# Causal masking of the diagonal score blocks in layer 1's attention, moved from TensorE to GpSimd after the exponential

A Trainium2 kernel in raw Bass, reviewed for correctness before it was run.

## The reference

~~~python
import numpy as np
import jax
import jax.numpy as jnp
def _softmax(x, axis=-1):
    return jax.nn.softmax(x, axis=axis)
def _gelu(x):
    return jax.nn.gelu(x, approximate=True)
def _silu(x):
    return jax.nn.silu(x)
def _sigmoid(x):
    return jax.nn.sigmoid(x)
def _layernorm(x, axis=-1, eps=1e-05):
    m = jnp.mean(x, axis=axis, keepdims=True)
    v = jnp.var(x, axis=axis, keepdims=True)
    return (x - m) / jnp.sqrt(v + eps)
def _scatter_add(tgt, idx, src, axis=0):
    return tgt.at[idx].add(src)
def _segment_sum(src, seg, n):
    return jax.ops.segment_sum(src, seg, n)
kernel_name = 'mk_prb_d2_jaxref_r4_4eaf77'
def setup_inputs(seed: int=0):
    np.random.seed(seed)
    _w = jnp.asarray
    def _L0_attn_setup():
        import jax, jax.numpy as jnp
        import numpy as np
        NUM_HEADS = 16
        key = jax.random.key(seed)
        k1, k2, k3 = jax.random.split(key, 3)
        B, D, N = (2, 512, 256)
        x = jax.random.normal(k1, (B, D, N), dtype=jnp.float32)
        W_qkv = jax.random.normal(k2, (N, 3 * N), dtype=jnp.float32) * (1.0 / np.sqrt(N))
        b_qkv = jax.random.normal(k3, (3 * N,), dtype=jnp.float32) * 0.01
        return {'x': x, 'W_qkv': W_qkv, 'b_qkv': b_qkv}
    _L0_attn_in = _L0_attn_setup()
    def _L0_ffn_setup():
        import jax, jax.numpy as jnp
        import numpy as np
        E, D, F = (8, 256, 1024)
        B, S = (4, 512)
        def _layernorm(x, g, b, eps=1e-05):
            mu = jnp.mean(x, axis=-1, keepdims=True)
            var = jnp.var(x, axis=-1, keepdims=True)
            return (x - mu) * jax.lax.rsqrt(var + eps) * g + b
        key = jax.random.key(seed)
        ks = jax.random.split(key, 5)
        return {'input_features': jax.random.normal(ks[0], (B, S, D), jnp.float32), 'centroids': jax.random.normal(ks[1], (E, D), jnp.float32) * 0.1, 'ln_g': jnp.ones((E, D), jnp.float32), 'ln_b': jnp.zeros((E, D), jnp.float32), 'w1': jax.random.normal(ks[2], (E, F, D), jnp.float32) * (1.0 / np.sqrt(D).astype(np.float32)), 'b1': jnp.zeros((E, F), jnp.float32), 'w2': jax.random.normal(ks[3], (E, D, F), jnp.float32) * (1.0 / np.sqrt(F).astype(np.float32)), 'b2': jnp.zeros((E, D), jnp.float32)}
    _L0_ffn_in = _L0_ffn_setup()
    def _L1_attn_setup():
        import jax, jax.numpy as jnp
        import numpy as np
        import math
        D_MODEL = 256
        NUM_HEADS = 16
        HEAD_DIM = D_MODEL // NUM_HEADS
        B, S = (2, 512)
        def _causal_attn(q, k, v):
            scale = 1.0 / math.sqrt(q.shape[-1])
            scores = jnp.einsum('bthd,bshd->bhts', q, k) * scale
            t = q.shape[1]
            mask = jnp.tril(jnp.ones((t, t), dtype=bool))
            scores = jnp.where(mask, scores, -jnp.inf)
            attn = jax.nn.softmax(scores, axis=-1)
            return jnp.einsum('bhts,bshd->bthd', attn, v)
        key = jax.random.key(seed)
        ks = jax.random.split(key, 7)
        sc = 0.02
        return {'x': jax.random.normal(ks[0], (B, S, D_MODEL), dtype=jnp.float32), 'Wqkv_w': jax.random.normal(ks[1], (3 * D_MODEL, D_MODEL), dtype=jnp.float32) * sc, 'Wqkv_b': jnp.zeros((3 * D_MODEL,), dtype=jnp.float32), 'conv_w': jax.random.normal(ks[2], (D_MODEL, D_MODEL, 3), dtype=jnp.float32) * sc, 'conv_b': jnp.zeros((D_MODEL,), dtype=jnp.float32), 'out_w': jax.random.normal(ks[3], (D_MODEL, D_MODEL), dtype=jnp.float32) * sc, 'out_b': jnp.zeros((D_MODEL,), dtype=jnp.float32)}
    _L1_attn_in = _L1_attn_setup()
    def _L1_ffn_setup():
        import jax, jax.numpy as jnp
        import numpy as np
        D_MODEL, D_FF, RANK = (256, 1024, 64)
        B, S = (4, 1024)
        key = jax.random.key(seed)
        ks = jax.random.split(key, 7)
        return {'x': jax.random.normal(ks[0], (B, S, D_MODEL), dtype=jnp.float32), 'U1': jax.random.normal(ks[1], (D_MODEL, RANK), dtype=jnp.float32) * 0.02, 'V1': jax.random.normal(ks[2], (RANK, D_FF), dtype=jnp.float32) * 0.02, 'b1': jnp.zeros((D_FF,), dtype=jnp.float32), 'U2': jax.random.normal(ks[3], (D_FF, RANK), dtype=jnp.float32) * 0.02, 'V2': jax.random.normal(ks[4], (RANK, D_MODEL), dtype=jnp.float32) * 0.02, 'b2': jnp.zeros((D_MODEL,), dtype=jnp.float32)}
    _L1_ffn_in = _L1_ffn_setup()
    _d = {'L0_attn_x': _L0_attn_in['x'], 'L0_attn_W_qkv': _L0_attn_in['W_qkv'], 'L0_attn_b_qkv': _L0_attn_in['b_qkv'], 'L0_ffn_centroids': _L0_ffn_in['centroids'], 'L0_ffn_ln_g': _L0_ffn_in['ln_g'], 'L0_ffn_ln_b': _L0_ffn_in['ln_b'], 'L0_ffn_w1': _L0_ffn_in['w1'], 'L0_ffn_b1': _L0_ffn_in['b1'], 'L0_ffn_w2': _L0_ffn_in['w2'], 'L0_ffn_b2': _L0_ffn_in['b2'], 'L1_attn_Wqkv_w': _L1_attn_in['Wqkv_w'], 'L1_attn_Wqkv_b': _L1_attn_in['Wqkv_b'], 'L1_attn_conv_w': _L1_attn_in['conv_w'], 'L1_attn_conv_b': _L1_attn_in['conv_b'], 'L1_attn_out_w': _L1_attn_in['out_w'], 'L1_attn_out_b': _L1_attn_in['out_b'], 'L1_ffn_U1': _L1_ffn_in['U1'], 'L1_ffn_V1': _L1_ffn_in['V1'], 'L1_ffn_b1': _L1_ffn_in['b1'], 'L1_ffn_U2': _L1_ffn_in['U2'], 'L1_ffn_V2': _L1_ffn_in['V2'], 'L1_ffn_b2': _L1_ffn_in['b2']}
    _x0 = _d['L0_attn_x']
    _d['L0_attn_x'] = jax.random.normal(jax.random.fold_in(jax.random.key(seed), 1), (8, 512, 256), dtype=_x0.dtype)
    del _x0
    return _d
def reference(L0_attn_x, L0_attn_W_qkv, L0_attn_b_qkv, L0_ffn_centroids, L0_ffn_ln_g, L0_ffn_ln_b, L0_ffn_w1, L0_ffn_b1, L0_ffn_w2, L0_ffn_b2, L1_attn_Wqkv_w, L1_attn_Wqkv_b, L1_attn_conv_w, L1_attn_conv_b, L1_attn_out_w, L1_attn_out_b, L1_ffn_U1, L1_ffn_V1, L1_ffn_b1, L1_ffn_U2, L1_ffn_V2, L1_ffn_b2):
    def _L0_attn_ref(x, W_qkv, b_qkv):
        import jax, jax.numpy as jnp
        import numpy as np
        NUM_HEADS = 16
        B, D, N = x.shape
        H = NUM_HEADS
        p = N // H
        qkv = (x @ W_qkv + b_qkv).reshape(B, D, 3, H, p).transpose(2, 0, 3, 1, 4)
        q, k, v = (qkv[0], qkv[1], qkv[2])
        scores = jax.nn.softmax(jnp.einsum('bhip,bhjp->bhij', q, k), axis=-1)
        out = jnp.einsum('bhij,bhjp->bhip', scores, v)
        return out.reshape(B, D, N)
    def _L0_ffn_ref(input_features, centroids, ln_g, ln_b, w1, b1, w2, b2):
        import jax, jax.numpy as jnp
        import numpy as np
        E, D, F = (8, 256, 1024)
        B, S = (4, 512)
        def _layernorm(x, g, b, eps=1e-05):
            mu = jnp.mean(x, axis=-1, keepdims=True)
            var = jnp.var(x, axis=-1, keepdims=True)
            return (x - mu) * jax.lax.rsqrt(var + eps) * g + b
        Bf, Sf, Df = input_features.shape
        x = input_features.reshape(-1, Df)
        aff = x @ centroids.T
        assign = jnp.argmax(aff, axis=1)
        order = jnp.argsort(assign)
        xs = x[order]
        es = assign[order]
        alpha = jax.nn.sigmoid(jnp.take_along_axis(aff[order], es[:, None], axis=1))
        nE = centroids.shape[0]
        y = jnp.zeros_like(xs)
        for e in range(nE):
            h = _layernorm(xs, ln_g[e], ln_b[e])
            h = jax.nn.relu(h @ w1[e].T + b1[e])
            ye = xs + h @ w2[e].T + b2[e]
            y = y + jnp.where((es == e)[:, None], ye, 0.0)
        out_sorted = alpha * y + (1.0 - alpha) * xs
        inv = jnp.argsort(order)
        return out_sorted[inv].reshape(Bf, Sf, Df)
    def _L1_attn_ref(x, Wqkv_w, Wqkv_b, conv_w, conv_b, out_w, out_b):
        import jax, jax.numpy as jnp
        import numpy as np
        import math
        D_MODEL = 256
        NUM_HEADS = 16
        HEAD_DIM = D_MODEL // NUM_HEADS
        B, S = (2, 512)
        def _causal_attn(q, k, v):
            scale = 1.0 / math.sqrt(q.shape[-1])
            scores = jnp.einsum('bthd,bshd->bhts', q, k) * scale
            t = q.shape[1]
            mask = jnp.tril(jnp.ones((t, t), dtype=bool))
            scores = jnp.where(mask, scores, -jnp.inf)
            attn = jax.nn.softmax(scores, axis=-1)
            return jnp.einsum('bhts,bshd->bthd', attn, v)
        b, s, d = x.shape
        qkv = x @ Wqkv_w.T + Wqkv_b
        qkv = qkv.reshape(b, s, 3, NUM_HEADS, HEAD_DIM)
        q, k, v = (qkv[:, :, 0], qkv[:, :, 1], qkv[:, :, 2])
        ctx = _causal_attn(q, k, v)
        ctx_c = ctx.reshape(b, s, d).transpose(0, 2, 1)
        conv_out = jax.lax.conv_general_dilated(ctx_c, conv_w, window_strides=(1,), padding=[(1, 1)], dimension_numbers=('NCH', 'OIH', 'NCH')) + conv_b[None, :, None]
        q2 = conv_out.transpose(0, 2, 1).reshape(b, s, NUM_HEADS, HEAD_DIM)
        ctx2 = _causal_attn(q2, k, v)
        out = ctx2.reshape(b, s, d) @ out_w.T + out_b
        return out
    def _L1_ffn_ref(x, U1, V1, b1, U2, V2, b2):
        import jax, jax.numpy as jnp
        import numpy as np
        D_MODEL, D_FF, RANK = (256, 1024, 64)
        B, S = (4, 1024)
        P = jnp.einsum('bsd,dr->bsr', x, U1)
        H = jax.nn.gelu(jnp.einsum('bsr,rf->bsf', P, V1) + b1)
        Q = jnp.einsum('bsf,fr->bsr', H, U2)
        return jnp.einsum('bsr,rd->bsd', Q, V2) + b2
    x = L0_attn_x
    xn = _layernorm(x, axis=-1)
    x = x + _L0_attn_ref(xn, L0_attn_W_qkv, L0_attn_b_qkv) + _L0_ffn_ref(xn, L0_ffn_centroids, L0_ffn_ln_g, L0_ffn_ln_b, L0_ffn_w1, L0_ffn_b1, L0_ffn_w2, L0_ffn_b2)
    xn = _layernorm(x, axis=-1)
    x = x + _L1_attn_ref(xn, L1_attn_Wqkv_w, L1_attn_Wqkv_b, L1_attn_conv_w, L1_attn_conv_b, L1_attn_out_w, L1_attn_out_b) + _L1_ffn_ref(xn, L1_ffn_U1, L1_ffn_V1, L1_ffn_b1, L1_ffn_U2, L1_ffn_V2, L1_ffn_b2)
    return x
_drawn_inputs = setup_inputs
def setup_inputs(seed=0):
    import zlib
    import numpy as np
    out = dict(_drawn_inputs(seed))
    spreads = {'L0_ffn_ln_g': (1.0, 0.2),
     'L0_ffn_ln_b': (0.0, 0.281),
     'L0_ffn_b1': (0.0, 0.277),
     'L0_ffn_b2': (0.0, 0.1),
     'L1_attn_Wqkv_b': (0.0, 0.558),
     'L1_attn_conv_b': (0.0, 0.8),
     'L1_attn_out_b': (0.0, 0.8),
     'L1_ffn_b1': (0.0, 0.8),
     'L1_ffn_b2': (0.0, 0.8)}
    factors = {'L0_attn_b_qkv': 7.923,
     'L1_attn_Wqkv_w': 8.0,
     'L1_attn_conv_w': 8.0,
     'L1_attn_out_w': 3.492,
     'L1_ffn_U1': 8.0,
     'L1_ffn_V1': 8.0,
     'L1_ffn_U2': 8.0,
     'L1_ffn_V2': 8.0}
    for name, (base, spread) in spreads.items():
        noise = np.random.default_rng([zlib.crc32(name.encode()), seed]).standard_normal(out[name].shape)
        drawn = base * np.exp(spread * noise) if base else spread * noise
        out[name] = jnp.asarray(drawn.astype(out[name].dtype))
    for name, factor in factors.items():
        out[name] = (out[name] * factor).astype(out[name].dtype)
    return out
~~~

## The kernel before

This version passed the check below.

Parts that the change does not touch are left out, as marked.

~~~python
import concourse.bass as bass
from concourse import mybir
from contextlib import ExitStack
F32 = mybir.dt.float32
BF = mybir.dt.bfloat16
I32 = mybir.dt.int32
U32 = mybir.dt.uint32
ALU = mybir.AluOpType
ACT = mybir.ActivationFunctionType
AX = mybir.AxisListType
NB = 8
NT = 32
NE = 8
TM = 39
EPS = 1e-5
NEG = -(2.0 ** 127)
ONES = 1.0 + 0x3F80 * 2.0 ** -23
DOWN = dict(base=0, pattern=[[-1, 128]], channel_multiplier=1)
QP, KP = (0, 0, 0, 1, 1, 2), (0, 1, 2, 0, 1, 0)
class Waits:
    def __init__(self, engine):
        self.engine = engine
# ... lines 23 to 45 left out
NUM = {(u.kind, u.b, u.c): u.n for u in UNITS0 + UNITS1}
QK = {}
# ... lines 48 to 50 left out
VN = {}
# ... lines 52 to 54 left out
BEFORE_K = {}
# ... lines 56 to 71 left out
GROUPS = ((0,), (1, 2, 3), (4, 5, 6, 7))
GROUP = {_b: _i for _i, _g in enumerate(GROUPS) for _b in _g}
FIRST = LAYER1 + 23
def s1_bank(k):
    return k % 2 if k < LAYER1 else 2 + (k - LAYER1) % 2 if k < FIRST else (k - FIRST) % 3
def exps_of(u, kb):
    return (4, 4, 2, 1)[kb] if u.causal else 4
def exps_before(u, g, kb):
    before = 512 + 22 * (u.n - 16) if u.causal else 32 * u.n
    return before + sum(exps_of(u, k % 4) for k in range(4 * g + kb))
TOPS = {}
# ... lines 83 to 208 left out
class Memory:
    def __init__(self, nc, ctx):
        def sb(name, shape, dt=F32):
            return ctx.enter_context(nc.sbuf_tensor("t_" + name, shape, dt))
        def ps(name):
            return ctx.enter_context(nc.psum_tensor("p_" + name, [128, 512], F32))
# ... lines 215 to 217 left out
        R3 = sb("R3", [128, 1632])
        r2b = R2[:, :].bitcast(BF)
        self.QA = [r2b[:, i * 4096:(i + 1) * 4096].rearrange("p (h n) -> p h n", h=8) for i in (4, 0, 2)]
        self.KA = [r2b[:, i * 4096:(i + 1) * 4096].rearrange("p (h n) -> p h n", h=8) for i in (5, 1, 3)]
# ... lines 222 to 231 left out
        self.S1 = [ps(f"S1{i}") for i in range(3)]
        self.S2 = [ps(f"S2{i}") for i in range(2)]
        self.PV = ps("PV")
        self.MB = [ps("Ma"), ps("Mb"), self.S1[2]]
        self.S1.append(self.MB[0])
        self.ident = sb("ident", [128, 128])
        self.WQ = sb("WQ", [128, 2, 768])
        self.BQK = sb("BQK", [128, 4])
        self.BV = sb("BV", [128, 256])
        self.CT = sb("CT", [128, 2, NE])
        self.GB = sb("GB", [128, NE, 4])
        self.mv = sb("mv", [128, NT, 2])
        self.rs = sb("rs", [128, NT])
        self.rs2 = sb("rs2", [128, NT])
        self.nt = sb("nt_", [128, NT])
        self.nu = sb("nu_", [128, NT])
        self.nw = sb("nw_", [128, NT])
        self.rsa, self.rsb = sb("rsa", [128, NT]), sb("rsb", [128, NT])
        self.bsa, self.bsb = sb("bsa", [128, NT]), sb("bsb", [128, NT])
        NM = sb("NM", [128, 3080])
        self.maskq = NM[:, 0:256].bitcast(BF)
        self.identb, self.maskk = NM[:, 256:320].bitcast(BF), NM[:, 320:384].bitcast(BF)
        self.xn = [NM[:, i * 1024:(i + 1) * 1024].rearrange("p (k n) -> p k n", k=4) for i in range(2)]
        self.cT = NM[:, 2048:3076].rearrange("p (c n) -> p c n", c=2)
        self.xTb = sb("xTb", [128, 2, 512])
        self.xT0[0] = self.xTb
        self.AF = sb("AF", [128, NT, NE])
        self.spl = sb("spl", [128, 2, 3, 512], BF)
        self.rr = sb("rr", [128, 512])
        self.mx = sb("mx", [128, 2, 16])
        self.msp = sb("msp", [16, 3, 128], BF)
        self.mrr = sb("mrr", [16, 128])
        self.O = sb("O", [128, 512])
        self.OW = R3[:, 0:512].rearrange("p (c n) -> p c n", c=2)
        self.rc = sb("rc", [128, 4, 4])
        self.rc0 = sb("rc0", [128, 16])
        self.on = sb("on", [128, 256])
        self.on0 = self.on[:, :].rearrange("p (r d) -> p r d", r=16)
        self.sts = sb("sts", [128, NT, 6])
        self.h0b = self.xn0
        self.ks = nc.dram_tensor("ks", (16, 128, 3, 512), BF).ap()
        self.h0d = nc.dram_tensor("h0d", (4096, 256), F32).ap()
        self.ysd = nc.dram_tensor("ysd", (TM * 128, 256), F32).ap()
        self.xTd = nc.dram_tensor("xTd", (NB, 128, 2, 512), F32).ap()
        self.hTd = nc.dram_tensor("hTd", (TM, 128, 2, 128), F32).ap()
        def room(i):
            return NM[:, i * 256:(i + 1) * 256].rearrange("p (t e) -> p t e", e=NE)
        self.bt, self.bh = R1[0:72, 0:256], R1[0:72, 256:512].bitcast(BF)[:, 0:256]
        self.br, self.bm = R1[0:72, 512:768], R1[0:72, 768:1024].bitcast(BF)[:, 0:256]
        self.B2 = sb("B2", [72, 256], BF)
        self.own = sb("own", [72, TM], BF)
        self.pid, self.pidf = sb("pid", [128, 1], I32), sb("pidf", [128, 1])
        self.B1T = sb("B1T", [128, NE, 8])
        self.tri, self.onesf = NM[:, 2048:2176], NM[:, 2176:2304]
        self.io8 = sb("io8", [128, NE])
        self.ioT = sb("ioT", [128, TM])
        self.pf = sb("pf", [128, 1])
        self.aT = [NM[0:8, i * 512:i * 512 + 512] for i in range(2)]
        self.io128 = NM[:, 2920:3048]
        nmb = NM[:, :].bitcast(BF)
        self.hot = [nmb[:, 4816 + i * 512:5328 + i * 512].rearrange("p (t n) -> p t n", t=4) for i in range(2)]
        self.col = nmb[:, 0:NT * 2 * TM].rearrange("p (t n) -> p t n", t=NT)
        self.sums, self.toks = NM[:, 1248:1248 + 2 * TM], NM[:, 1328:1328 + TM]
        self.amax = NM[:, 2344:2376]
        self.alpha = sb("alpha", [128, NT])
        self.eq, self.oh, self.wi = room(0), room(1), room(2)
        self.tt = [room(3), room(4)]
        self.tot = room(5)
        self.emin = NM[:, 1848:1880]
        self.te = [NM[:, 2376:2384], NM[:, 2384:2392]]
        self.tl = NM[:, 2392:2400]
        self.tli = NM[:, 2400:2408].bitcast(I32)
        self.slotf = NM[:, 1880:1912]
        self.sloti = sb("sloti", [128, NT], I32)
        self.lo7 = NM[:, 1976:2008].bitcast(I32)
        self.hi7 = NM[:, 2008:2040].bitcast(I32)
        self.lof = NM[:, 1912:1944]
        self.hif = NM[:, 1944:1976]
        self.tcm = NM[:, 1536:1536 + TM * NE].rearrange("p (t e) -> p t e", e=NE)
        self.texf = NM[:, 2304:2304 + TM]
        self.texp = sb("texp", [128, TM], I32)
        self.gidx = sb("gidx", [128, TM], I32)
        self.hs = [NM[:, i * 256:(i + 1) * 256] for i in range(2)]
        self.hT = [NM[:, i * 256:256 + i * 256].rearrange("p (c n) -> p c n", c=2) for i in (2, 3, 0, 1)]
        self.AA = [NM[:, 1024 + i * 512:1536 + i * 512] for i in range(2)]
        self.AT = NM[:, 2048:2560].rearrange("p (k n) -> p k n", k=4)
        self.Y = [NM[:, 2560 + i * 256:2816 + i * 256] for i in range(2)]
        r2c = R2[:, :].bitcast(BF)
        self.gy = [R1[:, 14080 + i * 256:14336 + i * 256] for i in range(8)]
        self.CW = R1[:, 12544:14080].rearrange("p (a n) -> p a n", a=6)
# ... lines 322 to 341 left out
        self.P1 = [[R2[:, 12288 + 512 * j:12800 + 512 * j] for j in range(4)],
                   [R2[:, 14336 + 384 * j:14720 + 384 * j] for j in range(4)],
                   [(R2[:, 15872:16384], R3[:, 512:1024])[j // 2][:, 256 * (j % 2):256 * (j % 2) + 256] for j in range(4)],
                   [R3[:, 1024 + 128 * j:1152 + 128 * j] for j in range(4)]]
        self.P1X = [[p.rearrange("p (j n) -> p j n", j=1) for p in self.P1[0]],
                    [p.rearrange("p (j n) -> p j n", j=1) for p in self.P1[1]],
                    [R2[:, 15872:16384].rearrange("p (j n) -> p j n", j=2),
# ... lines 349 to 354 left out
class Signals:
    def __init__(self, nc, ctx):
        def sem(name):
            return ctx.enter_context(nc.semaphore(name))
        self.consts = sem("consts")
        self.tri, self.masks = sem("tri"), sem("masks")
        self.att_ready = sem("att_ready")
        self.d_x = [sem(f"d_x{b}") for b in range(NB)]
        self.d_w, self.d_w1, self.d_w2 = sem("d_w"), sem("d_w1"), sem("d_w2")
        self.d_b, self.d_b1 = sem("d_b"), sem("d_b1")
        self.d_l0, self.d_l1, self.d_l2 = sem("d_l0"), sem("d_l1"), sem("d_l2")
        self.seed0, self.rstd0 = [sem("seed00"), sem("seed01")], [sem("rstd00"), sem("rstd01")]
        self.nu0 = sem("nu0")
        self.xn_done = sem("xn_done")
        self.d_xT, self.d_xl = [None] + [sem(f"d_xT{b}") for b in range(1, NB)], sem("d_xl")
        self.h0_done, self.d_h0 = sem("h0_done"), [sem(f"d_h0{b}") for b in range(NB)]
        self.xT_mm, self.xT_done = sem("xT_mm"), sem("xT_done")
        self.x_base = sem("x_base")
        self.af_mm, self.aT_done, self.aT_mm, self.af_done = sem("af_mm"), sem("aT_done"), sem("aT_mm"), sem("af_done")
        self.qk_mm, self.hi_done, self.rr_done = sem("qk_mm"), sem("hi_done"), sem("rr_done")
        self.lo_done = sem("lo_done")
        self.d_ks = sem("d_ks")
        self.d_f = [[sem(f"d_f{z}{i}") for i in range(3)] for z in range(2)]
        self.v_mm, self.v_done = sem("v_mm"), sem("v_done")
        self.s1_mm, self.s1_read = sem("s1_mm"), sem("s1_read")
        self.msp_done = sem("msp_done")
        self.d_mq = [[sem(f"d_mq{i}{g}") for g in range(2)] for i in range(3)]
        self.s2_mm, self.s2_exp = sem("s2_mm"), sem("s2_exp")
        self.pv_mm, self.pv_read = sem("pv_mm"), sem("pv_read")
        self.on_done, self.x_add = sem("on_done"), sem("x_add")
        self.amax, self.alpha_exp = sem("amax"), sem("alpha_exp")
        self.onehot, self.count_mm = sem("onehot"), sem("count_mm")
        self.counts = sem("counts")
        self.slot, self.tex, self.idx = sem("slot"), sem("tex"), sem("idx")
        self.parted = sem("parted")
        self.col_done = sem("col_done")
        self.hot_done, self.place_mm, self.place_sum = sem("hot_done"), sem("place_mm"), sem("place_sum")
        self.b_zero, self.bsplit = sem("b_zero"), sem("bsplit")
        self.d_hs = [sem(f"d_hs{i}") for i in range(2)]
        self.d_ht = [sem(f"d_ht{i}") for i in range(4)]
        self.hT_mm, self.hT_done = sem("hT_mm"), sem("hT_done")
        self.up_mm, self.up_done = sem("up_mm"), sem("up_done")
        self.turn_mm, self.turn_done = sem("turn_mm"), sem("turn_done")
        self.y_mm, self.y_done = sem("y_mm"), sem("y_done")
        self.d_y = [sem("d_y0"), sem("d_y1")]
        self.d_ya = [sem("d_ya0"), sem("d_ya1")]
        self.d_gy = [sem(f"d_gy{i}") for i in range(8)]
        self.joined = [sem(f"joined{i}") for i in range(8)]
        self.v1_parts = sem("v1_parts")
        self.nT_mm, self.nT_done = sem("nT_mm"), sem("nT_done")
# ... lines 405 to 414 left out
class Engine:
    def __init__(self, nc, engine, memory, signals, counts):
# ... lines 417 to 421 left out
        self.banks = 0
        if engine is not None:
            self.e = Waits(engine)
            self.begin()
        program(self)
        if engine is not None:
            self.end()
    def begin(self): pass
# ... lines 430 to 435 left out
    def causal_masks(self): pass
    def bank(self):
        self.banks += 1
        return self.banks % 3
# ... lines 440 to 454 left out
    def turns(self, i):
        banks = {}
        group = GROUPS[i]
        for n in range(len(group) + (2 if i else 0)):
            if n < len(group):
                for c in range(2):
                    self.turn_x(group[n], c, self.bank())
                    yield
            if i and 0 < n <= len(group):
# ... lines 464 to 498 left out
    def twice(self, b, k): pass
    def base(self, b):
        for k in range(4):
            self.add_norm(b, k)
# ... lines 503 to 765 left out
    def finish(self):
        (u, g, kb), self.late = self.late, None
        self.product(u, g, kb)
        if kb == 3:
            yield
            yield from self.close(u, g)
    def scores(self, u, g, kb, j0, per, n0): pass
    def product(self, u, g, kb): pass
    def close(self, u, g):
        return steps(1)
class TensorE(Engine):
# ... lines 777 to 780 left out
    def mbank(self, i, sem, value):
# ... lines 782 to 784 left out
        return self.m.MB[i]
    def turn4(self, bank, src, c):
        for k in range(4):
            t = self.nc.tensor.transpose(bank[:, k * 128:(k + 1) * 128], src[:, k, c * 128:(c + 1) * 128],
                                         self.m.ident[:, :])
        return t
    def turn_x(self, b, c, i):
        e, m, s = self.e, self.m, self.s
        M = self.mbank(i, s.xT_done, 2 * b + c + 1)
# ... lines 794 to 796 left out
    def affinity(self, b, i):
        e, m, s = self.e, self.m, self.s
        M = self.mbank(i, s.aT_done, b + 1)
# ... lines 800 to 804 left out
    def turn_a(self, b, i):
        e, m, s = self.e, self.m, self.s
        M = self.mbank(i, s.af_done, b + 1)
# ... lines 808 to 811 left out
    def project0(self, u, z, i):
# ... lines 813 to 818 left out
        if z < 2:
            M = self.mbank(i, s.rr_done, QK[u.n, z])
            self.query_key(u, z, m.xTb, M)
        else:
            M = self.mbank(i, s.v_done, VN[0, u.b, u.c])
            self.value(u, m.xTb, M)
    def query_key(self, u, z, xT, M):
        m = self.m
        off = 256 * z + 128 * u.c
        for cc in range(2):
            t = self.nc.tensor.matmul(M[:, :], m.WQ[:, cc, off:off + 128], xT[:, cc, :], start=(cc == 0), stop=(cc == 1))
        t.then_inc(self.s.qk_mm, 1)
    def value(self, u, xT, M):
        m = self.m
        off = 512 + 128 * u.c
        for k in range(4):
            for cc in range(2):
                t = self.nc.tensor.matmul(
                    M[:, k * 128:(k + 1) * 128], xT[:, cc, k * 128:(k + 1) * 128], m.WQ[:, cc, off:off + 128],
                    start=(cc == 0), stop=(cc == 1))
        t.then_inc(self.s.v_mm, 1)
    def maxp0(self, u):
        e, m, s = self.e, self.m, self.s
        qa, ka = m.QA[u.buf], m.KA[u.buf]
        e.wait_ge(s.d_f[0][u.buf], 96 * u.fill)
        e.wait_ge(s.d_f[1][u.buf], 96 * u.fill)
        for g in range(2):
            for qb, (j,) in packs_of(u):
                k, self.s1 = self.s1, self.s1 + 1
                if k >= 2:
                    e.wait_ge(s.s1_read, k - 1)
                self.nc.tensor.matmul(m.S1[s1_bank(k)][:, :], qa[0:96, 4 * g + j, qb * 128:(qb + 1) * 128],
                                      ka[0:96, 4 * g + j, 0:512], start=True, stop=True).then_inc(s.s1_mm, 1)
                yield
            self.turn_m(u, g)
            yield
    def top(self, u, g, qb, js):
        e, m, s = self.e, self.m, self.s
        qa, ka = m.QA[u.buf], m.KA[u.buf]
        e.wait_ge(s.d_f[0][u.buf], 96 * u.fill)
        e.wait_ge(s.d_f[1][u.buf], 96 * u.fill)
        n = 128 * (qb + 1)
        k, self.s1 = self.s1, self.s1 + 1
        self.s1_free(k)
        bank = m.S1[s1_bank(k)][:, 0:len(js) * n].rearrange("p (j n) -> p j n", j=len(js))
        for z, j in enumerate(js):
            h = 4 * g + j
            t = self.nc.tensor.matmul(bank[:, z, :], qa[0:96, h, qb * 128:(qb + 1) * 128], ka[0:96, h, 0:n],
                                      start=True, stop=True)
        t.then_inc(s.s1_mm, 1)
    def s1_free(self, k):
# ... lines 870 to 878 left out
    def turn_m(self, u, g):
        e, m, s = self.e, self.m, self.s
        k, self.s1 = self.s1, self.s1 + 1
        if u.causal:
            self.s1_free(k)
        e.wait_ge(s.s1_read, TOPS[u.n, g])
        self.nc.tensor.transpose(m.S1[s1_bank(k)][0:16, 0:128], m.mx[:, g, :], m.ident[:, :]).then_inc(s.s1_mm, 1)
    def scores(self, u, g, kb, j0, per, n0):
        e, m, s = self.e, self.m, self.s
        qa, ka = m.QA[u.buf], m.KA[u.buf]
        if u.causal:
            e.wait_ge(s.ones_rows, 12 if u.n >= 18 else 8)
        else:
            e.wait_ge(s.att_ready, 1)
        e.wait_ge(s.d_mq[u.buf][g], 48 * u.fill)
        k, self.s2 = self.s2, self.s2 + 1
        n = 512 - n0
        bank = m.s2_bank(k)[:, 0:per * n].rearrange("p (j n) -> p j n", j=per)
        if k >= 2:
            e.wait_ge(s.s2_exp, k - 1)
        for z in range(per):
            h = 4 * g + j0 + z
            t = self.nc.tensor.matmul(bank[:, z, :], ka[0:99, h, kb * 128:(kb + 1) * 128], qa[0:99, h, n0:512],
                                      start=True, stop=not u.causal)
            if u.causal:
                e.wait_ge(s.masks, 6)
                t = self.nc.tensor.matmul(bank[:, z, 0:128], m.identb, m.maskk, start=False, stop=True)
        t.then_inc(s.s2_mm, 1)
    def product(self, u, g, kb):
        e, m, s = self.e, self.m, self.s
        p = 8 * u.n + 4 * g + kb
        n0 = 128 * kb if u.causal else 0
        vt = m.v_tile(u)
        e.wait_ge(s.s2_exp, exps_before(u, g, kb) + exps_of(u, kb))
        e.wait_ge(s.v_done, VN[min(u.kind, 1), u.b, u.c])
        if kb == 0:
            e.wait_ge(s.pv_read, 2 * u.n + g)
        for j in range(4):
            t = self.nc.tensor.matmul(m.PV[32 * j:32 * j + 17, n0:512], vt[:, kb, 4 * g + j, :],
                                      m.P1[kb][j] if u.causal else m.P[p % 2][:, j, :], start=(kb == 0), stop=(kb == 3),
                                      skip_group_check=True)
        t.then_inc(s.pv_mm, 1)
    def turn_o(self, u, g):
        e, m, s = self.e, self.m, self.s
        M = self.mbank(1, s.ctx_done, 2 * (u.n - 16) + g + 1)
        e.wait_ge(s.pv_read, 2 * u.n + g + 1)
        for k in range(4):
            t = self.nc.tensor.transpose(M[:, k * 128:(k + 1) * 128], m.O[:, k * 128:(k + 1) * 128], m.ident[:, :])
        t.then_inc(s.oT_mm, 1)
    def routing(self):
        e, m, s = self.e, self.m, self.s
        yield from steps(8)
        M = self.mbank(self.route_bank, s.counts, 1)
        ohf = m.oh[:, :, :].rearrange("p t e -> p (t e)")
        e.wait_ge(s.onehot, 1)
        e.wait_ge(s.tri, 4)
        self.nc.tensor.matmul(M[:, 0:256], m.tri, ohf, start=True, stop=True)
        self.nc.tensor.matmul(M[:, 256:512], m.onesf, ohf, start=True, stop=True).then_inc(s.count_mm, 1)
        yield from steps(38)
    def place(self, c, i):
        e, m, s = self.e, self.m, self.s
        M = self.mbank(i, s.place_sum, c + 1)
        e.wait_ge(s.col_done, 1)
        e.wait_ge(s.hot_done, c + 1)
        for t in range(4):
            x = self.nc.tensor.matmul(M[:, 0:2 * TM], m.hot[c % 2][:, t, :], m.col[:, 4 * c + t, :],
                                      start=(t == 0), stop=(t == 3))
        x.then_inc(s.place_mm, 1)
# ... lines 947 to 951 left out
    def head(self, t, i):
        e, m, s = self.e, self.m, self.s
        self.regs[t] = self.raw.value_load(m.texp[0:1, t:t + 1], min_val=0, max_val=NE - 1)
        M = self.mbank(i, s.hT_done, t + 1)
        e.wait_ge(s.d_hs[t % 2], 16 * (t // 2 + 1))
        for c in range(2):
            x = self.nc.tensor.transpose(M[:, c * 128:(c + 1) * 128], m.hs[t % 2][:, c * 128:(c + 1) * 128],
                                         m.ident[:, :])
        x.then_inc(s.hT_mm, 1)
    def up(self, p, t, c, i):
        e, m, s = self.e, self.m, self.s
        n = p * TM + t
        if c == 0:
# ... lines 965 to 969 left out
            else:
                e.wait_ge(s.d_ht[t % 4], fetched(t))
        z = self.nc.tensor.matmul(m.MB[i][:, :], m.hT[t % (4 if p else 2)][:, c, :],
                                  m.W1[:, bass.ds(self.regs[t], 1), c, :], start=(c == 0), stop=(c == 1))
        if c == 1:
            z.then_inc(s.up_mm, 1)
    def turn(self, p, t, i):
        e, m, s = self.e, self.m, self.s
        n = p * TM + t
        M = self.mbank(i, s.turn_done, n + 1)
        e.wait_ge(s.up_done, n + 1)
        for k in range(4):
            x = self.nc.tensor.transpose(M[:, k * 128:(k + 1) * 128], m.AA[n % 2][:, k * 128:(k + 1) * 128],
                                         m.ident[:, :])
        x.then_inc(s.turn_mm, 1)
    def down(self, p, t, h, i):
# ... lines 986 to 990 left out
        M = m.MB[i]
        for k in (2 * h, 2 * h + 1):
            x = self.nc.tensor.matmul(M[:, 0:256], m.AT[:, k, :],
                                      m.W2[:, bass.ds(self.regs[t], 1), k * 256:k * 256 + 256],
                                      start=(k == 0), stop=(p == 1 and k == 3))
# ... lines 996 to 1001 left out
    def ffn_begin(self):
        e, s = self.e, self.s
        e.wait_ge(s.s2_exp, 512)
        e.wait_ge(s.s1_read, LAYER1)
        e.wait_ge(s.pv_read, 32)
        e.wait_ge(s.y_done, 2 * TM)
        e.wait_ge(*self.mfree[2])
    def turn_n(self, b):
        e, m, s = self.e, self.m, self.s
        for c in range(2):
            M = self.mbank(0, s.nT_done, 2 * b + c + 1)
# ... lines 1013 to 1015 left out
    def near(self, b):
        e, m, s = self.e, self.m, self.s
        M = self.mbank(0, s.p_res, b + 1)
# ... lines 1019 to 1044 left out
    def second(self, b, f):
# ... lines 1046 to 1051 left out
        self.nc.tensor.matmul(m.qb[b % 2][64 * h:64 * h + 64, :], m.U2[:, f, :], m.HT[k % 4],
                              start=(f < 2), stop=(f >= 6), skip_group_check=True).then_inc(s.u2_mm, 1)
    def tail(self, b):
        e, m, s = self.e, self.m, self.s
# ... lines 1056 to 1059 left out
        for h in range(2):
            M = self.mbank(1, s.y2_add, 2 * b + h + 1)
# ... lines 1062 to 1068 left out
    def part(self, u, z, k):
# ... lines 1070 to 1076 left out
        M = m.MB[i]
# ... lines 1078 to 1090 left out
    def turn_c(self, u, c):
        e, m, s, b = self.e, self.m, self.s, u.b
        M = self.mbank(c, s.ct_done, 2 * b + c + 1)
# ... lines 1094 to 1111 left out
    def turn_f(self, u, c):
        e, m, s, b = self.e, self.m, self.s, u.b
        M = self.mbank(1, s.ft_done, 2 * b + c + 1)
        e.wait_ge(s.ctx_done, 2 * (u.n - 16) + 2)
        self.turn4(M, m.CTX[2], c).then_inc(s.ft_mm, 1)
    def out(self, u, h):
        e, m, s, b = self.e, self.m, self.s, u.b
        M = self.mbank(0, s.out_add, 2 * b + h + 1)
# ... lines 1120 to 1127 left out
class VectorE(Engine):
# ... lines 1129 to 1192 left out
    def norm(self, b, xn):
# ... lines 1194 to 1200 left out
        for k in range(4):
# ... lines 1202 to 1206 left out
            yield
    def residue(self, u, z, bank, bias):
        nc, e, m, s = self.nc, self.e, self.m, self.s
        i = QK[u.n, z]
        e.wait_ge(s.hi_done, i)
        e.wait_ge(s.lo_done, i - 1)
        nc.vector.scalar_tensor_tensor(out=m.rr[:, :], in0=bank[:, :], scalar=bias, in1=m.spl[:, z, 0, :],
                                       op0=ALU.add, op1=ALU.subtract).then_inc(s.rr_done, 1)
    def project0(self, u, z, i):
# ... lines 1216 to 1218 left out
        else:
            self.value(u, m.MB[i])
    def value(self, u, bank):
        nc, e, m, s, c = self.nc, self.e, self.m, self.s, u.c
        e.wait_ge(s.v_mm, VN[u.kind, u.b, c])
# ... lines 1224 to 1226 left out
            e.wait_ge(s.pv_mm, 8 * (NUM[2, u.b - 4, c] + 1))
        nc.vector.tensor_tensor(
            m.v_tile(u)[:, :, :, 0:16], bank[:, :].rearrange("p (k h d) -> p k h d", k=4, h=8),
            m.BV[:, c * 128:c * 128 + 128].rearrange("p (o h d) -> p o h d", o=1, h=8).to_broadcast([128, 4, 8, 16]),
            ALU.add).then_inc(s.v_done, 1)
    def maxp0(self, u):
        nc, e, m, s = self.nc, self.e, self.m, self.s
        for g in range(2):
            for qb, (j,) in packs_of(u):
                k, self.s1 = self.s1, self.s1 + 1
                e.wait_ge(s.s1_mm, k + 1)
                nc.vector.tensor_reduce(m.mx[:, g, 4 * j + qb:4 * j + qb + 1], m.S1[s1_bank(k)][:, :], AX.X,
                                        ALU.max).then_inc(s.s1_read, 1)
                yield
            self.split_m(u, g)
            yield
    def top(self, u, g, qb, js):
        nc, e, m, s = self.nc, self.e, self.m, self.s
        n = 128 * (qb + 1)
        k, self.s1 = self.s1, self.s1 + 1
        e.wait_ge(s.s1_mm, k + 1)
        e.wait_ge(s.masks, 4)
        for z, j in enumerate(js):
            sc = m.S1[s1_bank(k)][:, z * n:z * n + n]
            x = nc.vector.tensor_tensor_reduce(
                out=sc, in0=sc, in1=m.maskq[:, 512 - n:512], scale=1.0, scalar=NEG, op0=ALU.add, op1=ALU.max,
                accum_out=m.mx[:, g, 4 * j + qb:4 * j + qb + 1])
        x.then_inc(s.s1_read, 1)
    def split_m(self, u, g):
        nc, e, m, s = self.nc, self.e, self.m, self.s
        k, self.s1 = self.s1, self.s1 + 1
        M = m.S1[s1_bank(k)]
        e.wait_ge(s.s1_mm, k + 1)
        if g:
            e.wait_ge(s.d_mq[u.buf][0], 48 * u.fill)
        elif u.n:
            e.wait_ge(s.d_mq[(u.n - 1) % 3][1], 48 * ((u.n - 1) // 3 + 1))
        a = self.mark(nc.vector.tensor_scalar(m.msp[:, 0, :], M[0:16, 0:128], -1.0, None, ALU.mult))
        e.wait_ge(s.v_own, a)
        nc.vector.scalar_tensor_tensor(
            out=m.mrr[:, :], in0=M[0:16, 0:128], scalar=-1.0, in1=m.msp[:, 0, :],
            op0=ALU.mult, op1=ALU.subtract).then_inc(s.s1_read, 1)
        e.wait_ge(s.s1_read, k + 1)
# ... lines 1270 to 1461 left out
    def sum_up(self, c, i):
        e, m, s, v = self.e, self.m, self.s, self.nc.vector
        M = m.MB[i][:, 0:2 * TM]
# ... lines 1465 to 1525 left out
    def ffn_begin(self):
        e, m, s, v = self.e, self.m, self.s, self.nc.vector
        e.wait_ge(s.v_own, self.v1)
        e.wait_ge(s.s2_exp, 512)
        v.tensor_copy(m.VA[0:64], m.V1a[0:64])
        v.tensor_copy(m.VA[64:128], m.V1b[64:128])
# ... lines 1532 to 1587 left out
class ScalarE(Engine):
# ... lines 1589 to 1631 left out
    def load_w(self, p, x, z):
# ... lines 1633 to 1642 left out
        self.raw.dma_start(m.W1[:, x, :, :], m.w1[:, x, :].rearrange("p (c n) -> p c n", c=2)[:, :, 512 * p:512 * p + 512]
                           ).then_inc(s.d_w1, 16)
    def high(self, u, z, bank, bias):
        nc, e, m, s = self.nc, self.e, self.m, self.s
        e.wait_ge(s.qk_mm, QK[u.n, z])
        before = BEFORE_K[u.n] if z else (UNITS0 + UNITS1)[u.n - 1] if u.n else None
        if before is not None:
            e.wait_ge(s.d_f[z][before.buf], 96 * before.fill)
            if z and before.kind == 1:
                e.wait_ge(s.d_ks, 16 * (VN[1, before.b, before.c] - 16))
        e.wait_ge(s.d_w, 80)
        nc.scalar.activation(m.spl[:, z, 0, :], bank[:, :], ACT.Identity, bias=bias).then_inc(s.hi_done, 1)
    def scores(self, u, g, kb, j0, per, n0):
        nc, e, m, s = self.nc, self.e, self.m, self.s
        p = 8 * u.n + 4 * g + kb
# ... lines 1658 to 1668 left out
        nc.scalar.activation(
            m.P1X[kb][j0 // per] if u.causal else m.P[p % 2][:, j0:j0 + per, :],
            m.s2_bank(k)[:, 0:per * n].rearrange("p (j n) -> p j n", j=per),
            ACT.Exp, scale=0.25 if u.causal else 1.0).then_inc(s.s2_exp, 1)
    def copy_o(self, u, g):
        nc, e, m, s = self.nc, self.e, self.m, self.s
# ... lines 1675 to 1759 left out
            self.high(u, z, m.MB[bank_of(u, z)], m.BQK[:, 2 * z + c:2 * z + c + 1])
        else:
            self.high(u, z, m.MB[0], m.CB[:, c:c + 1])
    def keep_c(self, u, c):
        e, m, s, b = self.e, self.m, self.s, u.b
        e.wait_ge(s.ct_mm, 2 * b + c + 1)
        e.wait_ge(s.pads, 1)
        if b:
            e.wait_ge(s.qk_mm, QK[NUM[2, b - 1, 1], 0])
        self.nc.scalar.copy(m.cT[:, c, 1:513], m.MB[c][:, :]).then_inc(s.ct_done, 1)
    def keep_f(self, u, c):
        e, m, s, b = self.e, self.m, self.s, u.b
        e.wait_ge(s.ft_mm, 2 * b + c + 1)
        if b:
            e.wait_ge(s.out_mm, 2 * b)
        self.nc.scalar.copy(m.c2T[:, c, :], m.MB[1][:, :]).then_inc(s.ft_done, 1)
class GpSimdE(Engine):
    def begin(self):
        g, e, m, s = self.nc.gpsimd, self.e, self.m, self.s
        self.own = 0
        self.rstds = len(GROUPS)
        self.idle = set()
        g.memset(m.ident[:, :], 0.0).then_inc(s.consts, 1)
        e.wait_ge(s.consts, 1)
        g.affine_select(out=m.ident[:, :], in_=m.ident[:, :], compare_op=ALU.not_equal, fill=1.0,
                        **DOWN).then_inc(s.consts, 1)
        for t, pattern, cm in ((m.io8, [[1, NE]], 0), (m.ioT, [[1, TM]], 0), (m.pid, [[0, 1]], 1), (m.pf, [[0, 1]], 1)):
            g.iota(t[:, :], pattern=pattern, base=0, channel_multiplier=cm,
                   allow_small_or_imprecise_dtypes=True).then_inc(s.consts, 1)
    def mark(self, instruction):
        instruction.then_inc(self.s.g_own, 1)
        self.own += 1
        return self.own
    def iterate(self, y, nu, w, w2):
        g, e, s = self.nc.gpsimd, self.e, self.s
        for i in range(3):
            a = self.mark(g.tensor_tensor(w, y, y, ALU.mult))
            e.wait_ge(s.g_own, a)
            a = self.mark(g.tensor_tensor(w2, w, nu, ALU.mult))
            e.wait_ge(s.g_own, a)
            a = self.mark(g.tensor_scalar(w, w2, -0.5, 1.5, ALU.mult, ALU.add))
            e.wait_ge(s.g_own, a)
            x = g.tensor_tensor(y, y, w, ALU.mult)
# ... lines 1803 to 1814 left out
    def newton0(self, i, j):
        g, e, m, s = self.nc.gpsimd, self.e, self.m, self.s
        lo, hi = 4 * GROUPS[i][0], 4 * GROUPS[i][-1] + 4
        nu, w, w2, rs, rs2 = m.nu[:, lo:hi], m.nt[:, lo:hi], m.nw[:, lo:hi], m.rs[:, lo:hi], m.rs2[:, lo:hi]
# ... lines 1819 to 1840 left out
    def load_w(self, p, x, z):
# ... lines 1842 to 1846 left out
        else:
            e.wait_ge(s.y_mm, TM)
        self.nc.gpsimd.dma_start(m.W2[:, x, :], m.w2[:, x, 1024 * p:1024 * p + 1024]).then_inc(s.d_w2, 16)
    def low(self, u, z):
        g, e, m, s = self.nc.gpsimd, self.e, self.m, self.s
        i = QK[u.n, z]
        e.wait_ge(s.rr_done, i)
        e.wait_ge(s.g_own, self.mark(g.tensor_copy(m.spl[:, z, 1, :], m.rr[:, :])))
        g.tensor_tensor(m.spl[:, z, 2, :], m.rr[:, :], m.spl[:, z, 1, :], ALU.subtract).then_inc(s.lo_done, 1)
    def close(self, u, g):
        yield
        if u.kind == 0:
# ... lines 1859 to 1861 left out
            e.wait_ge(s.x_base, u.b + 1)
            self.nc.gpsimd.tensor_tensor(tgt, tgt, m.on0, ALU.add).then_inc(s.x_add, 1)
    def routing(self):
        g, e, m, s = self.nc.gpsimd, self.e, self.m, self.s
        g.memset(m.tri, 0.0).then_inc(s.tri, 1)
        g.memset(m.onesf, 1.0).then_inc(s.tri, 1)
        g.iota(m.io128, pattern=[[1, 128]], base=0, channel_multiplier=0,
               allow_small_or_imprecise_dtypes=True).then_inc(s.tri, 1)
        e.wait_ge(s.tri, 1)
        g.affine_select(out=m.tri, in_=m.tri, compare_op=ALU.is_ge, fill=1.0, **DOWN).then_inc(s.tri, 1)
        yield from steps(46)
    def hot_columns(self):
        g, e, m, s = self.nc.gpsimd, self.e, self.m, self.s
        e.wait_ge(s.parted, 1)
        e.wait_ge(s.consts, 6)
# ... lines 1877 to 1885 left out
    def fetch(self, p, t):
# ... lines 1887 to 1893 left out
        if t >= 2:
            e.wait_ge(s.hT_mm, t - 1)
        self.nc.gpsimd.indirect_dma_start(
            m.hs[t % 2], None, m.h0d,
            bass.IndirectOffsetOnAxis(ap=m.gidx[:, t:t + 1].bitcast(U32), axis=0)).then_inc(s.d_hs[t % 2], 16)
    def down(self, p, t, h, i):
# ... lines 1900 to 1903 left out
        e.wait_ge(s.d_y[t % 2], 16 * (t // 2 + 1))
        self.nc.gpsimd.dma_start(m.ysd[t * 128:(t + 1) * 128, :], m.Y[n % 2], accum_op=ALU.add).then_inc(s.d_ya[t % 2], 16)
    def arrivals_begin(self):
        e, s = self.e, self.s
        e.wait_ge(s.y_mm, 2 * TM)
        e.wait_ge(s.d_ya[0], 16 * 20)
        e.wait_ge(s.d_ya[1], 16 * 19)
        e.wait_ge(s.slot, 1)
    def gathers(self, b):
        e, m, s = self.e, self.m, self.s
        for t in range(4 * b, 4 * b + 4):
            if t >= 8:
                e.wait_ge(s.joined[t % 8], t // 8)
            self.nc.gpsimd.indirect_dma_start(
                m.gy[t % 8], None, m.ysd,
                bass.IndirectOffsetOnAxis(ap=m.sloti[:, t:t + 1].bitcast(U32), axis=0)).then_inc(s.d_gy[t % 8], 16)
            yield
    def add_biases(self):
        e, m, s = self.e, self.m, self.s
        e.wait_ge(s.d_l1, 112)
        self.bias = self.mark(self.nc.gpsimd.tensor_tensor(m.OB, m.OB, m.FB, ALU.add))
    def causal_masks(self):
        g, e, m, s = self.nc.gpsimd, self.e, self.m, self.s
        e.wait_ge(s.nT_mm, 2 * NB - 2)
        for t in (m.maskq, m.identb, m.maskk):
            g.memset(t, 0.0).then_inc(s.masks, 1)
        e.wait_ge(s.masks, 3)
        g.affine_select(out=m.maskq[:, 384:512], in_=m.maskq[:, 384:512], compare_op=ALU.is_ge, fill=NEG,
                        **DOWN).then_inc(s.masks, 1)
        g.affine_select(out=m.identb, in_=m.identb, compare_op=ALU.not_equal, fill=1.0, **DOWN).then_inc(s.masks, 1)
        g.affine_select(out=m.maskk, in_=m.maskk, compare_op=ALU.is_ge, fill=NEG, base=0, pattern=[[1, 128]],
                        channel_multiplier=-1).then_inc(s.masks, 1)
    def joined(self, b):
        yield from steps(8)
        yield from self.newton(self.m.rs[:, 4 * b:4 * b + 4], 4 * b, 4 * b + 4)
        yield from steps(4)
    def tail(self, b):
        e, m, s = self.e, self.m, self.s
        yield from steps(6)
        if b == 0:
            self.add_biases()
        tb = m.X[:, 4 * b:4 * b + 4, :]
        e.wait_ge(s.y2_add, 2 * b + 2)
        e.wait_ge(s.g_own, self.bias)
        self.nc.gpsimd.tensor_tensor(
            tb, tb, m.OB.rearrange("p (o n) -> p o n", o=1).to_broadcast([128, 4, 256]), ALU.add).then_inc(s.x2_base, 1)
    def rest(self, u, z):
        self.low(u, z)
class SyncE(Engine):
    def begin(self):
        e, m, s = self.e, self.m, self.s
        self.load_rows(0)
        for view, src in ((m.WQ[:], m.wqkv0), (m.BQK[:], m.bqk0),
# ... lines 1957 to 2059 left out
COUNTS = []
# ... lines 2061 to 2086 left out
_ARGS = ["x", "wqkv0", "bqk0", "bv0", "cent", "gb", "w1", "b1", "w2", "b2", "wqkv1", "bqk1", "bv1", "convw", "convb",
         "outw", "outb", "u1", "v1", "fb1", "u2", "v2", "fb2"]
def kernel(**inputs):
# ... lines 2090 to 2127 left out
    for name in _ARGS:
        arrays[f"in_{name}"] = np.ascontiguousarray(a[name])
        args.append(nc.dram_tensor(f"in_{name}", a[name].shape, F32, kind="ExternalInput").ap())
    args.append(nc.dram_tensor("out", (4096, 256), F32, kind="ExternalOutput").ap())
# ... lines 2132 to 2135 left out
~~~

## The change

Layer 1's two causal attentions masked each diagonal 128×128 block with a second matmul that added an identity-times-mask product in PSUM before the exponential. This version drops that matmul. GpSimd now zeroes the entries whose key lies after the query in the exponentiated tile, with an in-place `affine_select`, and counts each one on a new semaphore `cleared`. The value product waits on `cleared`, and the two constant tiles `identb` and `maskk` go away, which takes work off TensorE.

~~~diff
--- before.py
+++ after.py
@@ -249,9 +249,8 @@
         self.rsa, self.rsb = sb("rsa", [128, NT]), sb("rsb", [128, NT])
         self.bsa, self.bsb = sb("bsa", [128, NT]), sb("bsb", [128, NT])
         NM = sb("NM", [128, 3080])
         self.maskq = NM[:, 0:256].bitcast(BF)
-        self.identb, self.maskk = NM[:, 256:320].bitcast(BF), NM[:, 320:384].bitcast(BF)
         self.xn = [NM[:, i * 1024:(i + 1) * 1024].rearrange("p (k n) -> p k n", k=4) for i in range(2)]
         self.cT = NM[:, 2048:3076].rearrange("p (c n) -> p c n", c=2)
         self.xTb = sb("xTb", [128, 2, 512])
         self.xT0[0] = self.xTb
@@ -379,8 +378,9 @@
         self.s1_mm, self.s1_read = sem("s1_mm"), sem("s1_read")
         self.msp_done = sem("msp_done")
         self.d_mq = [[sem(f"d_mq{i}{g}") for g in range(2)] for i in range(3)]
         self.s2_mm, self.s2_exp = sem("s2_mm"), sem("s2_exp")
+        self.cleared = sem("cleared")
         self.pv_mm, self.pv_read = sem("pv_mm"), sem("pv_read")
         self.on_done, self.x_add = sem("on_done"), sem("x_add")
         self.amax, self.alpha_exp = sem("amax"), sem("alpha_exp")
         self.onehot, self.count_mm = sem("onehot"), sem("count_mm")
@@ -898,19 +898,20 @@
             e.wait_ge(s.s2_exp, k - 1)
         for z in range(per):
             h = 4 * g + j0 + z
             t = self.nc.tensor.matmul(bank[:, z, :], ka[0:99, h, kb * 128:(kb + 1) * 128], qa[0:99, h, n0:512],
-                                      start=True, stop=not u.causal)
-            if u.causal:
-                e.wait_ge(s.masks, 6)
-                t = self.nc.tensor.matmul(bank[:, z, 0:128], m.identb, m.maskk, start=False, stop=True)
+                                      start=True, stop=True)
         t.then_inc(s.s2_mm, 1)
     def product(self, u, g, kb):
         e, m, s = self.e, self.m, self.s
         p = 8 * u.n + 4 * g + kb
         n0 = 128 * kb if u.causal else 0
         vt = m.v_tile(u)
-        e.wait_ge(s.s2_exp, exps_before(u, g, kb) + exps_of(u, kb))
+        done = exps_before(u, g, kb) + exps_of(u, kb)
+        if u.causal:
+            e.wait_ge(s.cleared, done - 512)
+        else:
+            e.wait_ge(s.s2_exp, done)
         e.wait_ge(s.v_done, VN[min(u.kind, 1), u.b, u.c])
         if kb == 0:
             e.wait_ge(s.pv_read, 2 * u.n + g)
         for j in range(4):
@@ -1244,9 +1245,9 @@
         nc, e, m, s = self.nc, self.e, self.m, self.s
         n = 128 * (qb + 1)
         k, self.s1 = self.s1, self.s1 + 1
         e.wait_ge(s.s1_mm, k + 1)
-        e.wait_ge(s.masks, 4)
+        e.wait_ge(s.masks, 2)
         for z, j in enumerate(js):
             sc = m.S1[s1_bank(k)][:, z * n:z * n + n]
             x = nc.vector.tensor_tensor_reduce(
                 out=sc, in0=sc, in1=m.maskq[:, 512 - n:512], scale=1.0, scalar=NEG, op0=ALU.add, op1=ALU.max,
@@ -1777,9 +1778,9 @@
     def begin(self):
         g, e, m, s = self.nc.gpsimd, self.e, self.m, self.s
         self.own = 0
         self.rstds = len(GROUPS)
-        self.idle = set()
+        self.s2 = 0
         g.memset(m.ident[:, :], 0.0).then_inc(s.consts, 1)
         e.wait_ge(s.consts, 1)
         g.affine_select(out=m.ident[:, :], in_=m.ident[:, :], compare_op=ALU.not_equal, fill=1.0,
                         **DOWN).then_inc(s.consts, 1)
@@ -1924,16 +1925,21 @@
         self.bias = self.mark(self.nc.gpsimd.tensor_tensor(m.OB, m.OB, m.FB, ALU.add))
     def causal_masks(self):
         g, e, m, s = self.nc.gpsimd, self.e, self.m, self.s
         e.wait_ge(s.nT_mm, 2 * NB - 2)
-        for t in (m.maskq, m.identb, m.maskk):
-            g.memset(t, 0.0).then_inc(s.masks, 1)
-        e.wait_ge(s.masks, 3)
+        g.memset(m.maskq, 0.0).then_inc(s.masks, 1)
+        e.wait_ge(s.masks, 1)
         g.affine_select(out=m.maskq[:, 384:512], in_=m.maskq[:, 384:512], compare_op=ALU.is_ge, fill=NEG,
                         **DOWN).then_inc(s.masks, 1)
-        g.affine_select(out=m.identb, in_=m.identb, compare_op=ALU.not_equal, fill=1.0, **DOWN).then_inc(s.masks, 1)
-        g.affine_select(out=m.maskk, in_=m.maskk, compare_op=ALU.is_ge, fill=NEG, base=0, pattern=[[1, 128]],
-                        channel_multiplier=-1).then_inc(s.masks, 1)
+    def scores(self, u, g, kb, j0, per, n0):
+        if not u.causal:
+            return
+        e, m, s = self.e, self.m, self.s
+        k, self.s2 = self.s2, self.s2 + 1
+        e.wait_ge(s.s2_exp, 512 + k + 1)
+        diagonal = m.P1X[kb][j0 // per][:, :, 0:128]
+        self.nc.gpsimd.affine_select(out=diagonal, in_=diagonal, compare_op=ALU.is_ge, fill=0.0, base=0,
+                                     pattern=[[0, per], [1, 128]], channel_multiplier=-1).then_inc(s.cleared, 1)
     def joined(self, b):
         yield from steps(8)
         yield from self.newton(self.m.rs[:, 4 * b:4 * b + 4], 4 * b, 4 * b + 4)
         yield from steps(4)
~~~

## The check

The check is the build for the chip, then a run in the instruction-level simulator with its race detector on. The run must end, and the outputs must be finite and agree with the reference within bounds. The ways it can end:

A. it passes
B. a data race: two accesses to the same memory (SBUF, PSUM or DRAM) that nothing orders, a PSUM bank conflict among them
C. a semaphore race: a wait that different increments can meet, or an increment or clear that is not ordered with a wait and can change what the wait sees
D. deadlock or hang: instructions wait on each other for ever, whether the build finds the cycle, the simulator stops, or the run times out
E. NaN or inf turns up in an output or on the way
F. wrong values: finite, but they differ from the reference by more than the check allows
G. a read of memory that was never written or still holds another tile's data, or an access out of bounds
H. the build refuses the kernel: no space, an operand or instruction that the hardware rules do not allow, or a check of the builder such as low-precision accumulation
I. the chip stops the program with an error

## The review, before the run

**Counts.** A causal unit makes 4+4+2+1 = 11 exponentials per group and 22 per unit. Layer 0's 16 units make 16·32 = 512. The GpSimd `scores` waits for `s2_exp` at `512 + k + 1` and adds one to `cleared` per call. `product` waits for `done - 512`. For unit 16, group 0, kb 0 that is 4, which matches the four clears of kb 0. Safe.

**P1 tiles.**
- ScalarE writes the whole tile, GpSimd rewrites its first 128 columns, and TensorE reads it.
- `e.wait_ge(s.s2_exp, 512 + k + 1)` orders the first pair and `e.wait_ge(s.cleared, done - 512)` the second. Columns past 128 are ordered through the same chain.
- For reuse by the next group, ScalarE must already wait for the previous product, since each kb has one tile. That product now follows the clear, so the existing wait covers GpSimd's write too. The ScalarE lines are not shown, but the earlier version needed the same wait.

**S2 banks.** `scores` on TensorE still waits for `s2_exp` at `k - 1` before it refills a bank. Each head's matmul now has `start=True, stop=True` on its own columns with nothing accumulated later, so clearing the bank's written-bits does no harm.

**Masks.** GpSimd makes two increments (memset, `affine_select`), and VectorE waits for 2. The only shown wait for 6 was on TensorE and is gone.

**Shapes.** `P1X[kb][j0 // per][:, :, 0:128]` is [128, per, 128], and the pattern is `[[0, per], [1, 128]]`. The value is query minus key, kept at ≥ 0, the same test as the old `maskk`.

**Deadlock.** All engines follow one program order. The new GpSimd wait is on an exponential of the same step, and the new TensorE wait is on an earlier step. `self.idle` is removed and no shown line uses it.

**Numerics: the place that deserves the least trust.** The row maximum fed into rows 96–98 of the score product comes from `top`, which applies `maskq`, so it is the maximum over allowed keys only. Previously a forbidden entry got about −2^127 before `ACT.Exp`, and the exponential gave 0. Now ScalarE evaluates exp(0.25·(s − causal max)) on forbidden entries of the diagonal block, where the argument has no upper bound of 0.

Sizes for the first attention:
- `Wqkv_w` has spread 0.02·8 = 0.16 over 256 normalised inputs, so q, k and v have spread about 2.6.
- Scaled logits have spread about 0.25·2.6·2.6·4 ≈ 7. Even a five-sigma gap is about 35–50, so fp32 holds it.

Sizes for the second attention:
- The query comes from the convolution, with weights of spread 0.16 over 256·3 inputs. At query 0 there are 256·2 inputs, but the context there is a raw value row. The spread of q2 is about 9 either way.
- Scaled logits have spread about 0.25·9·2.56·4 ≈ 23.
- Query 0 may see only key 0. The largest of the other 127 keys in its block lies about 2.6 sigma up, so the mean gap is about 60 with a further spread of at least 23.
- fp32 exp overflows above 88.7. About one row in ten passes that at query 0 alone, and there are 8·16 = 128 such rows, besides queries 1, 2 and 3. Gaps near 120 are to be expected.

The Trainium skill's page "ScalarE: Activation LUTs" gives the operation as func(scale·in + bias) in fp32. Nothing in the call clamps the argument, and P1 is fp32. ScalarE therefore writes +inf into P1 in the second attention.

The `affine_select` then replaces those entries by 0 if it is a true select, so the final output could still be right. A finiteness check on what instructions write would stop the run at the exponential. A select done by multiplication would make NaN.

The main route to a pass is that intermediate infinities are tolerated.

Chances: A 0.24, B 0.04, C 0.01, D 0.04, E 0.59, F 0.02, G 0.01, H 0.04, I 0.01.

Forecast: E

## The result

The version produced NaN or inf.

~~~text
NonfiniteError: dt.float32@p_S20_set:[[512, 128], [1, 512]]_acted has 2 nonfinite elements, 0.0030517578125%
~~~

## Why

**The fault.** The change applies the causal mask after the exponential instead of before it. The exponential is then evaluated on forbidden scores whose argument has no upper bound.

Before the change, TensorE closed each causal score group with `t = self.nc.tensor.matmul(bank[:, z, 0:128], m.identb, m.maskk, start=False, stop=True)`. That added `NEG`, which is −2^127, wherever the key lies after the query. `ACT.Exp` returned 0 there. The change drops this matmul and sets `start=True, stop=True` on the score matmul, so the bank holds raw differences.

**The order of events.**
1. `top` on VectorE takes each row's maximum with `in1=m.maskq[:, 512 - n:512]`, so it covers allowed keys only.
2. `split_m` negates it and splits it into parts. The score product reads 99 rows (`ka[0:99, ...]`, `qa[0:99, ...]`) where `top` reads 96, so the maximum is subtracted there.
3. An allowed entry is then at most about 0. A forbidden entry is its own score minus a maximum in which it took no part, and early queries have few allowed keys. Query 0 has only key 0.
4. ScalarE computes `ACT.Exp, scale=0.25 if u.causal else 1.0`. fp32 exp overflows above about 88.7, so a raw gap above about 355 gives inf.
5. GpSimd's `affine_select` would put 0 there, but it waits for `e.wait_ge(s.s2_exp, 512 + k + 1)`. It comes after the exponential by construction.

**The message.** It names bank `p_S20` with access pattern `[[512, 128], [1, 512]]` and the suffix `_acted`, which fits the activation's result on the first S2 bank. The tile has 128·512 = 65,536 elements, and 2 of those are 0.0030517578125%. Two elements in 65,536 fit a tail of large gaps. The message does not give their positions. A wrong mask or a missing write would more likely spoil many entries at once.

**What the rest of the change does.** The `cleared` semaphore, the new waits in `product`, and the `masks` wait lowered from 4 to 2 do not cause this. The first two order the late clearing, the third matches the two increments left in `causal_masks`, and no race or hang was reported before the stop. The layer 0 exponentials are untouched.

**Repair.** No repair is shown. The smallest one the evidence supports is to mask before the exponential again:
- restore `identb`, `maskk`, their GpSimd set-up, the two-matmul group and the old `masks` and `s2_exp` waits;
- remove GpSimd's `scores` and `cleared`.

Apart from the `self.idle` and `self.s2` lines in GpSimd's `begin`, that is the earlier version, which passed, and it cures the cause. Capping the diagonal scores at 0 before the exponential while keeping the late clear would also bound the argument, at the cost of another pass over PSUM (not run). Taking the maximum over the whole diagonal block would be a poor repair. With gaps this large the allowed exponentials of an early row could underflow, and the row's sum could come out as 0 (not run).

**Not settled.**
- The message does not say which attention or unit failed. The estimated spreads point to the second.
- It does not fix `kb` either. Key blocks 0, 2 and 3 all fill 512 columns (1·512, 2·256, 4·128).
- Whether the final output would have been right was not run.

## On a chip

Possibly no harm: the affected entries are meant to be zero, and if GpSimd's `affine_select` is a true select, its 0 replaces whatever ScalarE wrote before TensorE reads the tile. If it is done by arithmetic on the old value, an inf would become NaN and spread through the product. Nothing shown settles how the chip performs that select or what its exp table returns above the overflow point, so this rests on the code alone.

## The review in hindsight

The review was right. The deciding step was to ask what the subtracted maximum covers once the mask has left the scores: "it is the maximum over allowed keys only", so on forbidden entries "the argument has no upper bound of 0". It then put numbers to the gap from the input factors, about 23 for the spread of the second attention's scaled logits against a limit of 88.7, instead of stopping at "could overflow".

It also saw that the late clear might still give a correct output and that a finiteness check on what instructions write, if there was one, would stop the run at the exponential, which is where the message shows it stopped. Its claim that the overflow comes in the second attention is an estimate that the message neither confirms nor denies.

## What to carry to other kernels

When a mask is moved from before an exponential to after it, check which entries the subtracted maximum covers: the subtraction does not bound the argument of an entry outside that set. Estimate the largest gap, its tail over all rows and heads included and not its mean, starting with the rows that have the fewest allowed entries; use the real scales of the inputs and compare the scaled gap with 88.7 for fp32. A later select that zeroes the bad entries does not help against a check that examines the activation's own result, as the one here does (`_acted`). Mask or cap the score before the exponential.
